# A change to a kernel

A Trainium2 kernel in raw Bass. Each change is traced through the code before it is run; then its result is given, and at the end why.

## The inputs

The reference program's inputs, by name, type and shape:

~~~text
x: float32 [12500, 64]
src: int32 [400000]
dst: int32 [400000]
edge_attr_32: float32 [400000, 32]
L0_gnn_u: float32 [16, 32]
L0_gnn_W1: float32 [192, 64]
L0_gnn_b1: float32 [64]
L0_gnn_W2: float32 [160, 64]
L0_gnn_b2: float32 [64]
L1_gnn_W1: float32 [64, 64]
L1_gnn_b1: float32 [64]
L1_gnn_We1: float32 [32, 64]
L1_gnn_be1: float32 [64]
L1_gnn_bias1: float32 [64]
L1_gnn_W2: float32 [64, 64]
L1_gnn_b2: float32 [64]
L1_gnn_We2: float32 [32, 64]
L1_gnn_be2: float32 [64]
L1_gnn_bias2: float32 [64]
L1_gnn_g1: float32 [64]
L1_gnn_beta1: float32 [64]
L1_gnn_g2: float32 [64]
L1_gnn_beta2: float32 [64]
~~~

## The kernel

This version passes the check below. Parts that the changes do not touch are left out, as marked.

~~~python
import concourse.bass as bass
from concourse import mybir
from contextlib import ExitStack
N, E, P, F, C, G = 12500, 400000, 128, 64, 32, 32
TILES = E // P
S = 5
STEPS = TILES // S
NB = -(-N // P)
NPAD = NB * P
GB = 7
NG = NB // GB
GW = GB * F
REST = N - (NB - 1) * P
STACK = 3
W0 = F + C
CAT = F + C + 2
ROWS = 125
PER = TILES // ROWS
EPS = 1e-5
HALF = P // 2
WM = 16
MW = E // WM
MOB = -(-MW // P)
MC = 5
MZERO = MOB * P - 1
WA = 64
AW = E // WA
AOB = 50
AZERO = AOB * P - 1
AOP = AOB // 2
AB = AOB + NB
AP_ = AB // 2
UNITS = (STEPS + 1) // 2
CYCLE = 16
CU = CYCLE // 2
CYCLES = STEPS // CYCLE
BUILD = AP_ // 2
HOT = 8
BATCH = 4
PAIR_BATCHES = P // BATCH
QH = NB // 2
def build(nc, a, out):
    fp32, i32, bf16 = mybir.dt.float32, mybir.dt.int32, mybir.dt.bfloat16
    ALU, ACT, AX = mybir.AluOpType, mybir.ActivationFunctionType, mybir.AxisListType
    ctx = ExitStack()
    with ctx:
        def sb(name, shape, dt=fp32):
            return ctx.enter_context(nc.sbuf_tensor(name, shape, dt))
        def sem(name):
            return ctx.enter_context(nc.semaphore(name))
        def dram(name, shape, dt=fp32):
            return nc.dram_tensor(name, shape, dt).ap()
        b_tab = dram("b_tab", (NPAD, W0))
        a_tab = dram("a_tab", (NPAD, F))
        src_rows = dram("src_rows", (AW, WA), i32)
        q_tab = dram("q_tab", (E, W0))
# ... lines 57 to 61 left out
        along = sb("along", [P, P])
# ... lines 63 to 143 left out
        stage = arena(0, (2, 2, NB, P), bf16)
# ... lines 145 to 148 left out
        hot_lo = edge_area(0, (2, HOT, P), bf16)
        hot_hi = edge_area(2 * HOT * P * 2, (2, HOT, NB), bf16)
# ... lines 151 to 157 left out
        before, shift, wrap = (over_area(n * P * 4, (P,)) for n in range(3))
# ... lines 159 to 164 left out
        at = 50176
# ... lines 166 to 175 left out
        at = 87808
# ... lines 177 to 179 left out
        a_back = arena(at + 2560, (2, F))
        a_carry_in = arena(at + 3072, (2, F))
        cat = arena(at + 3584, (2, CAT))
        cat_t = arena(at + 4368, (2 * P,), fp32, CAT)
        pair_out = arena(at + 5392, (2, F))
        square = arena(at + 5904, (2, F))
        total = arena(at + 6416, (2 * F,))
        square_total = arena(at + 6928, (2 * F,))
        rest = arena(at + 7440, (2, F))
        shift_t = arena(at + 7952, (P,), fp32, F)
        gain_t = arena(at + 8464, (1,), fp32, F)
        last_sum = arena(0, (2 * GB, F))
        last_square = [arena(n * 2 * GW * 4, (2 * GB, F)) for n in (1, 2)]
        psum = ctx.enter_context(nc.psum_tensor("psum", [P, 8, 512], fp32))
        stat_ps = psum[:, 7, :]
        along_ps = psum[:, 6, 0:P]
        ends_ps = psum[:, 6, :]
        def wide_ps(h):
            return psum[:, 2 * h:2 * h + 2, :].rearrange("p h n -> p (h n)")
        glob_ps = psum[:, 5, :]
        weights_in = sem("weights_in")
        firsts_in = sem("firsts_in")
        xt_in = [sem(f"xt_in{h}") for h in range(2)]
        tile_rows_in = [sem(f"tile_rows_in{h}") for h in range(2)]
        a_out = [sem(f"a_out{h}") for h in range(2)]
        b_out = [sem(f"b_out{h}") for h in range(2)]
        src_in = sem("src_in")
        src_turned_made = sem("src_turned_made")
        src_out = sem("src_out")
        dst_in = sem("dst_in")
        dst_padded = sem("dst_padded")
# ... lines 211 to 245 left out
        hot_made = sem("hot_made")
        built = sem("built")
        kept = sem("kept")
        adj_out = [sem(f"adj_out{h}") for h in range(2)]
# ... lines 250 to 312 left out
        class Count:
            def __init__(self, engine, own):
                self.engine, self.own, self.base, self.n = engine, own, 0, 0
            def note(self, ins):
                ins.then_inc(self.own, 1)
                self.n += 1
            def wait(self):
                self.engine.wait_ge(self.own, self.base + self.n)
            def link(self, ins):
                self.note(ins)
                self.wait()
        def wait(engine, on, value):
            if not isinstance(value, int) or value > 0:
                engine.wait_ge(on, value)
        def over(row, shape, axis):
            return row.unsqueeze(axis).to_broadcast(shape)
        def some(at, n):
            return slice(at, at + n) if isinstance(at, int) else bass.ds(at, n)
        def counted_loop(engine, count, begin, end, body):
            before_n = count.n
            body(begin)
            per = count.n - before_n
            origin = count.n
            with engine.Fori(begin + 1, end) as i:
                count.base, count.n = i * per + (origin - (begin + 1) * per), 0
                body(i)
            assert count.n == per, (count.n, per)
            count.base, count.n = 0, origin + (end - begin - 1) * per
        def first_pair(l):
            return (pair_out if l == 0 else conv[:, 0:2, :]).rearrange("p b f -> p (b f)")
        def last_pair(l):
            return (pair_out if l == 0 else conv[:, NB - 2:NB, :]).rearrange("p b f -> p (b f)")
        block = ctx.enter_context(nc.Block())
        @block.sync
        def _(sp):
# ... lines 348 to 369 left out
            for to, of in loads:
                sp.dma_start(to, of).then_inc(weights_in, 16)
            assert len(loads) == N_WEIGHTS
            def store_ab(g):
                h = g % 2
                at = slice(g * GB * P, (g + 1) * GB * P)
                sp.wait_ge(ab_kept, g + 1)
                sp.dma_start(b_tab[at, :].rearrange("(b p) f -> p b f", p=P), b_stage[:, h, :, :]).then_inc(b_out[h], 16)
                sp.dma_start(a_tab[at, :].rearrange("(b p) f -> p b f", p=P), a_stage[:, h, :, :]).then_inc(a_out[h], 16)
            def load_xt(to, g, used):
                if g >= 2:
                    sp.wait_ge(used, g - 1)
                sp.dma_start(to[0:F, g % 2, :], a["x_t"][:, g * GB * P:(g + 1) * GB * P]).then_inc(xt_in[g % 2], 16)
            for g in range(NG):
                load_xt(pre_xt, g, ab_done)
# ... lines 385 to 387 left out
            def load_unit(n0, us, one=False):
                k = slice(1, 2) if one else slice(0, 2)
                at = slice(0, 1) if one else some(n0, 2)
                sp.dma_start(index[:, us, k, :], a["src_steps"][at, :, :].rearrange("k p s -> p k s"))\
                    .then_inc(index_in[us], 16)
                sp.dma_start(eat[:, us, k, :, :], a["edge_t_steps"][at, :, :, :].rearrange("k c n e -> c k n e"))\
                    .then_inc(eat_in[us], 16)
            for u in range(3):
                load_unit(STEPS - 2 - 2 * u, u)
            sp.wait_ge(src_turned_made, 1)
            sp.dma_start(src_rows.rearrange("(q c) e -> q (c e)", q=ROWS),
                         src_turned.rearrange("p n s e -> p (n s e)")).then_inc(src_out, 16)
            sp.wait_ge(conts_kept, 1)
            sp.dma_start(m_cont[0:1], zero[0:1, 0:1]).then_inc(conts_out, 16)
            sp.dma_start(a_cont[0:1], zero[0:1, 0:1]).then_inc(conts_out, 16)
            sp.dma_start(m_cont[1:1 + NB * P].rearrange("(b p) -> b p", p=P), cont_t[:, 0, :]).then_inc(conts_out, 16)
            sp.dma_start(m_cont[1 + NB * P:1 + MOB * P].rearrange("(b p) -> b p", p=P), cont_t[:, 1, :]).then_inc(conts_out, 16)
            sp.dma_start(a_cont[1:1 + AOB * P].rearrange("(b p) -> b p", p=P), cont_t[0:AOB, 2, :]).then_inc(conts_out, 16)
            def store_pair(q, h):
                sp.wait_ge(kept, q * (2 * PAIR_BATCHES) + 2 * PAIR_BATCHES)
                for of in range(2):
                    sp.dma_start(adj[of][some(q, 1), :, :].rearrange("k p n -> (k p) n"),
                                 stage[:, h, of, :, :].rearrange("p n c -> p (n c)")).then_inc(adj_out[h], 16)
            q_windows = q_tab.rearrange("(w i) f -> w (i f)", i=WM)
            units_of = ((0, 1), (1, 2, 3), (3, 4), (4, 5, 6), (6, 7))
            def load_over(c, n):
                b = c * MC + n
                wait(sp, m_turned, b + (0 if n == 0 else -2 if n == 1 else -1))
                for uu in units_of[n]:
                    sp.wait_ge(q_out[uu % 4], (c * 2 + uu // 4) * 16 + 16)
                sp.nop(nofuse=True)
                sp.dma_start(over_win[n % 2].rearrange("p i f -> p (i f)"), q_windows[some(b * P, P), :])\
                    .then_inc(over_win_in[n], 16)
            def load_cont(b):
                wait(sp, m_scanned, b)
                sp.nop(nofuse=True)
                sp.dma_start(m_contb, m_cont[some(b * P, P)].partition_broadcast(W0)).then_inc(m_contb_in, 16)
            def store_carry(b):
                sp.wait_ge(m_back_kept, b + 1)
                sp.nop(nofuse=True)
                sp.dma_start(m_carry[some(b * P, P), :], m_back).then_inc(m_carry_out, 16)
            def over_unit(c, uu):
# ... lines 430 to 457 left out
            def tile_cycle(c, build_now, built_before):
                for uu in range(CU):
                    u, us = c * CU + uu, uu % 4
                    sp.wait_ge(added, u * 2 + 2)
                    sp.dma_start(q_tab.rearrange("(t p) f -> p t f", p=P)[:, some(u * (2 * S), 2 * S), :],
                                 rows[:, us, :, :, :].rearrange("p k s f -> p (k s) f")).then_inc(q_out[us], 16)
                    if not (isinstance(c, int) and c * CU + uu + 3 >= UNITS):
                        last_one = isinstance(c, int) and c * CU + uu + 3 == UNITS - 1
                        load_unit(c * -CYCLE + (STEPS - 2 - 2 * (uu + 3)), (uu + 3) % 4, last_one)
                    if uu == 4 and build_now:
                        store_pair(c * 2 - 2, 0)
                    if uu == 0 and built_before:
                        store_pair(c * 2 - 3, 1)
                    over_unit(c, uu)
# ... lines 472 to 494 left out
            for h in range(2):
                sp.wait_ge(a_out[h], 16 * NG // 2)
                sp.wait_ge(adj_out[h], 32 * BUILD)
            sp.dma_start(a_node[:, :, :], a_tab.rearrange("(b p) f -> p b f", p=P)).then_inc(a_node_in, 16)
            for u in range(4):
# ... lines 500 to 508 left out
                def load_contb(i, l=l):
                    if not (isinstance(i, int) and i == 0):
                        sp.wait_ge(a_scanned, i + l * AOP)
                    elif l == 0:
                        sp.wait_ge(x1_split, NG)
                    else:
                        sp.wait_ge(a_scanned, AOP)
                    sp.dma_start(a_contb[:, :], a_cont[some(i * (2 * P), 2 * P)].partition_broadcast(F))\
                        .then_inc(a_contb_in[l], 16)
                def load_adj(i, l=l):
                    for r in range(4):
                        if not (isinstance(i, int) and i == 0):
                            sp.wait_ge(adj_used[r], i + l * AP_)
                        elif l:
                            sp.wait_ge(adj_used[r], AP_)
                        sp.dma_start(ring[:, r, :, :].rearrange("p n c -> p (n c)"),
                                     adj[r // 2][some(i, 1), :, r % 2 * QH * P:(r % 2 + 1) * QH * P]
                                     .rearrange("k p n -> (k p) n")).then_inc(adj_in[r], 16)
# ... lines 527 to 545 left out
        def _(pool):
# ... lines 547 to 549 left out
            exact = dict(allow_small_or_imprecise_dtypes=True)
            nc.gpsimd.iota(along[:, :], pattern=[[1, P]], base=0, channel_multiplier=0, **exact).then_inc(consts, 1)
            nc.gpsimd.iota(node[:, :], pattern=[[P, NB]], base=0, channel_multiplier=1, **exact).then_inc(consts, 1)
            pool.wait_ge(pool_step, 6)
# ... lines 554 to 573 left out
            def gather_target(c, n):
                pool.wait_ge(over_target_made, c + 1)
                if not (isinstance(c, int) and c == 0):
                    pool.wait_ge(targeted, c * MC + (n + 1 - MC))
                pool.nop(nofuse=True)
                nc.gpsimd.indirect_dma_start(
                    a_w[:, n, :], None, a_tab[:, :],
                    bass.IndirectOffsetOnAxis(ap=over_target[:, n:n + 1], axis=0)).then_inc(a_w_in[n], 16)
            def gather_step(c, uu, k):
                us = uu % 4
                if k == 0:
                    use = c * 2 + uu // 4
                    if not (isinstance(use, int) and use == 0):
                        pool.wait_ge(q_out[us], use * 16)
                    pool.wait_ge(index_in[us], use * 16 + 16)
                    pool.nop(nofuse=True)
                for s in range(S):
                    nc.gpsimd.indirect_dma_start(
                        rows[:, us, k, S - 1 - s, :], None, b_tab[:, :],
                        bass.IndirectOffsetOnAxis(ap=index[:, us, 1 - k, s:s + 1], axis=0)).then_inc(rows_in[us][k], 16)
# ... lines 594 to 614 left out
            for h in range(2):
                pool.wait_ge(adj_out[h], 32 * BUILD)
            q_windows = q_tab.rearrange("(w i) f -> w (i f)", i=WM)
            for u in range(4):
                pool.wait_ge(q_out[u], 16 * len(range(u, UNITS, 4)))
            def gather_window(b):
                u = b % 4
                wait(pool, node_summed, b - 3 if b >= 4 else 0)
                nc.gpsimd.indirect_dma_start(
                    win[:, u, :, :].rearrange("p i f -> p (i f)"), None, q_windows,
                    bass.IndirectOffsetOnAxis(ap=m_window[:, b:b + 1], axis=0)).then_inc(win_got[u], 16)
            def gather_carry(b):
                g, q = b // GB, b % GB
                if g >= 2 and q == 0:
                    pool.wait_ge(agg_made, g - 1)
                nc.gpsimd.indirect_dma_start(
                    m_carry_in[:, g % 2, q, :], None, m_carry[:, :],
                    bass.IndirectOffsetOnAxis(ap=m_carried[:, b:b + 1], axis=0)).then_inc(m_carry_in_s[g % 2], 16)
# ... lines 633 to 639 left out
            for l in range(2):
                pool.wait_ge(a_carry_out[l], 16 * AOP)
                for i in range(NB // 2):
                    wait(pool, cat_made, i + l * (NB // 2))
                    for h in range(2):
                        b = 2 * i + h
# ... lines 646 to 654 left out
        def _(pe):
# ... lines 656 to 662 left out
            mm(stat_ps[:, 128:128 + NB], before[:, :], t[0][:, :], start=True, stop=True)
            mm(stat_ps[:, 256:256 + NB], ones[:, :], t[0][:, :], start=True, stop=True).then_inc(prefixed, 1)
            pe.wait_ge(weights_in, 16 * N_WEIGHTS)
            pe.wait_ge(globals_ready, 1)
            mm(glob_ps[:, 0:F], glob_b[:, :], w_glob[0][:, :], start=True, stop=True)
            mm(glob_ps[:, F:2 * F], glob_b[:, :], w_glob[1][:, :], start=True, stop=True).then_inc(globals_ps, 1)
            pe.wait_ge(globals_kept, 1)
            for g in range(NG):
# ... lines 671 to 688 left out
            pe.wait_ge(first_known, 1)
            mm(stat_ps[:, 0:NB], shift[:, :], first[:, 0:NB], start=True, stop=False)
            mm(stat_ps[:, 0:NB], wrap[:, :], first[:, 1:NB + 1], start=False, stop=True).then_inc(last_ps, 1)
            pe.wait_ge(ab_kept, NG)
            def before_add(c, j):
                uu, k = j // 2, j % 2
                us, half = uu % 4, k
                m = c * CYCLE + j
                use = c * 2 + uu // 4
                wait(pe, added, m - 1)
                if k == 0:
                    pe.wait_ge(eat_in[us], use * 16 + 16)
                pe.nop(nofuse=True)
                mm(psum[:, half, 2 * W0:5 * W0], eat[:, us, 1 - k, 0, :], w_edge[:, :], start=True, stop=True)
                mm(psum[:, half, 0:2 * W0], eat[0:2 * C, us, 1 - k, 1, :], w_edge[0:2 * C, W0:3 * W0], start=True, stop=True)\
                    .then_inc(pre_done, 1)
            def build_batches(c, j):
                for d in range(2):
                    n = j * 2 + d
                    s = (c - 1) * (2 * CYCLE) + n
                    pe.wait_ge(hot_made, s + 1)
                    for b in range(2):
                        r = s * 2 + b
                        bank = 2 + 2 * b
                        wait(pe, kept, r * 2 - 2)
                        pe.nop(nofuse=True)
                        for e in range(BATCH):
                            for h in range(2):
                                at = slice(h * HALF, (h + 1) * HALF)
                                one = mm(psum[:, bank + h, e * NB:(e + 1) * NB], hot_lo[at, d, b * BATCH + e, :],
                                         hot_hi[at, d, b * BATCH + e, :], start=True, stop=True)
                        one.then_inc(built, 1)
                    over_turn_at(c, j, d)
            def turn_codes():
                for n in range(2 * AP_):
                    g, q = n // 4, n % 4
                    if n % AP_ == 0:
                        pe.wait_ge(codes_made, n // AP_ + 1)
                    if q == 0 and g >= 2:
                        pe.wait_ge(codes_kept, g - 1)
                    of = (win_lo_f, win_hi_f)[n % 2][:, n // 2 * 2:n // 2 * 2 + 2, :].rearrange("p h e -> p (h e)")
                    one = nc.tensor.transpose(psum[:, 4 + g % 2, q * P:(q + 1) * P], of, ident[:, :])
                    if q == 3:
                        one.then_inc(codes_turned, 1)
                pe.wait_ge(codes_kept, AP_ // 2)
            def over_turn(b, n, part):
                if part == 0:
                    pe.wait_ge(halved, b + 1)
                    wait(pe, m_back_kept, b)
                    pe.nop(nofuse=True)
                for i in range(part * (WM // 4), (part + 1) * (WM // 4)):
                    one = mm(psum[0:W0, 7, 0:P], over_win[n % 2][:, i, :], ident[:, :], start=(i == 0), stop=(i == WM // 2 - 1))
                if part:
                    one.then_inc(m_turned, 1)
            def over_back(b):
                pe.wait_ge(m_scanned, b + 1)
                pe.nop(nofuse=True)
                nc.tensor.transpose(psum[:, 7, 256:256 + W0], m_run, ident[0:W0, 0:W0]).then_inc(m_backed, 1)
            def over_turn_at(c, j, part):
                if j in (2, 5):
                    if not (isinstance(c, int) and c == 0):
                        over_turn(c * MC - 2 + j // 5, 3 + j // 5, part)
                elif j in (8, 11, 14):
                    over_turn(c * MC + (j - 8) // 3, (j - 8) // 3, part)
            def over_back_at(c, j):
                b = c * MC
                if not (isinstance(c, int) and c == 0):
                    if j == 0:
                        over_back(b - 3)
                    elif j in (4, 7):
                        over_back(b - 2 + j // 7)
                if j in (10, 13):
                    over_back(b + (j - 10) // 3)
            def tile_cycle(c, build_now):
                for j in range(CYCLE):
                    if isinstance(c, int) and c * CYCLE + j + 2 >= STEPS:
                        pass
                    elif j + 2 < CYCLE:
                        before_add(c, j + 2)
                    else:
                        before_add(c + 1, j + 2 - CYCLE)
                    if isinstance(c, int) and c == 0 and j == 8:
                        turn_codes()
                    if build_now:
                        build_batches(c, j)
                    else:
                        over_turn_at(c, j, 0)
                        over_turn_at(c, j, 1)
                    over_back_at(c, j)
            before_add(0, 0)
            before_add(0, 1)
            tile_cycle(0, False)
            tile_cycle(1, True)
            with pe.Fori(2, BUILD + 1) as c:
                tile_cycle(c, True)
            tile_cycle(CYCLES - 1, False)
            pe.wait_ge(added, STEPS)
            pe.wait_ge(kept, 4 * PAIR_BATCHES * BUILD)
            over_back(MOB - 4)
            for b in range(MOB - 3, MOB):
                for part in range(2):
                    over_turn(b, b % MC, part)
                over_back(b)
            def node_sums(g):
                if g >= 2:
                    pe.wait_ge(agg_made, g - 1)
                for q in range(GB):
                    b = g * GB + q
                    pe.wait_ge(halved, MOB + b + 1)
                    for i in range(WM // 2):
                        one = mm(wide_ps(g % 2)[:, q * P:q * P + W0], ident[:, :], win[:, b % 4, i, :],
                                 start=(i == 0), stop=(i == WM // 2 - 1))
                    one.then_inc(node_summed, 1)
            def agg_turn(g):
                pe.wait_ge(agg_made, g + 1)
                if g >= 1:
                    pe.wait_ge(agg_t_made, g)
                for q in range(GB):
                    one = nc.tensor.transpose(wide_ps(2)[0:F, q * P:(q + 1) * P], n_sum[:, g % 2, q, 0:F], ident[:, :])
                one.then_inc(agg_turned, 1)
            def node_product(g):
                h = g % 2
                pe.wait_ge(agg_t_made, g + 1)
                if g >= 1:
                    pe.wait_ge(y_made, g)
                pe.wait_ge(xt_in[h], 16 * (NG // 2 + g // 2 + 1))
                for q in range(GB):
                    to = psum[:, 6, q * F:(q + 1) * F]
                    mm(to, agg_t[:, h, q * P:(q + 1) * P], w_2a[:, :], start=True, stop=False)
                    one = mm(to, xt[:, h, q * P:(q + 1) * P], w_2x[:, :], start=False, stop=True)
                one.then_inc(node0_out, 1)
# ... lines 820 to 823 left out
            for l in range(2):
# ... lines 825 to 841 left out
                def turn_out(i, l=l):
                    pe.wait_ge(reduced, i * 2 + 2 + l * (2 * AP_))
                    pe.nop(nofuse=True)
                    for h in range(2):
                        one = nc.tensor.transpose(psum[0:F, 2, h * P:(h + 1) * P], a_sum[:, h, :], ident[:, :])
                    one.then_inc(a_turned, 1)
                def turn_back(i, l=l):
                    pe.wait_ge(a_scanned, i + 1 + l * AOP)
                    if not (isinstance(i, int) and i == 0):
                        pe.wait_ge(a_back_kept, i + l * AOP)
                    pe.nop(nofuse=True)
                    for h in range(2):
                        one = nc.tensor.transpose(psum[:, 3, h * F:(h + 1) * F], a_run[:, h * P:(h + 1) * P],
                                                  ident[0:F, 0:F])
                    one.then_inc(a_backed, 1)
                def turn_cat(n, l=l):
                    pe.wait_ge(cat_made, n + 1 + l * (NB // 2))
                    for h in range(2):
                        one = nc.tensor.transpose(psum[0:CAT, 4, h * P:(h + 1) * P], cat[:, h, :], ident[:, :])
                    one.then_inc(cat_turned, 1)
                def product(n, l=l):
                    pe.wait_ge(cat_t_made, n + 1 + l * (NB // 2))
                    if not (isinstance(n, int) and n == 0):
                        pe.wait_ge(pair_made, n + l * (NB // 2))
                    for h in range(2):
                        one = mm(psum[:, 5, h * F:(h + 1) * F], cat_t[:, h * P:(h + 1) * P], w_cat[l][:, :],
                                 start=True, stop=True)
                    one.then_inc(node_out, 1)
                    if isinstance(n, int) and n == 0:
                        pe.wait_ge(first_kept, l + 1)
                        mm(stat_ps[:, 0:2 * F], ones[:, :], first_pair(l), start=True, stop=True).then_inc(guess_done, 1)
                def over_pair(i, l=l):
                    opens = isinstance(i, int) and i == 0
                    blocks(i, 0, False)
                    if not opens:
                        turn_out(i - 1)
                    blocks(i, 1, False)
                    if not opens:
                        turn_back(i - 1)
                def node_pair(i, l=l):
                    opens = isinstance(i, int) and i == AOP
                    blocks(i, 0, True)
                    if opens:
                        turn_out(i - 1)
                    else:
                        turn_cat(i - 1 - AOP)
                    blocks(i, 1, True)
                    if opens:
                        turn_back(i - 1)
                    else:
                        product(i - 1 - AOP)
# ... lines 893 to 904 left out
                mm(stat_ps[:, 2 * F:4 * F], ones[:, :], square_total, start=True, stop=False)
                mm(stat_ps[:, 3 * F:4 * F], unreal[:, :], square[:, 1, :], start=False, stop=True).then_inc(stat_done, 1)
                if l == 0:
                    pe.wait_ge(shift_known, 1)
                    nc.tensor.transpose(psum[0:F, 3, 0:P], gain[:, :], ident[:, :])
                    nc.tensor.transpose(psum[0:F, 3, P:2 * P], mean[:, :], ident[:, :]).then_inc(fold_turned, 1)
                    pe.wait_ge(fold_kept, 1)
                    mm(psum[:, 3, 2 * P:2 * P + F], shift_t, w_cat[1][0:F, :], start=True, stop=True).then_inc(fold_done, 1)
        @block.scalar
        def _(act):
# ... lines 915 to 930 left out
            for g in range(NG):
                h = g % 2
                of = wide_ps(h)[:, 0:GB * P].rearrange("p (q w) -> p q w", w=P)
                act.wait_ge(ab_done, g + 1)
                if g >= 2:
                    act.wait_ge(a_out[h], 16 * (g // 2))
                    act.wait_ge(b_out[h], 16 * (g // 2))
                copy(a_stage[:, h, :, :], of[:, :, 0:F])
                copy(b_stage[:, h, :, 0:F], of[:, :, F:P]).then_inc(ab_kept, 1)
            act.wait_ge(src_in, 16)
            copy(src_turned, src_nat.rearrange("p n e s -> p n s e")).then_inc(src_turned_made, 1)
            act.wait_ge(conts_turned, 1)
            copy(cont_t[:, 0:2, :].rearrange("p k e -> p (k e)"), glob_ps[0:NB, 0:2 * P])
            copy(cont_t[0:AOB, 2, :], glob_ps[0:AOB, 2 * P:3 * P]).then_inc(conts_kept, 1)
            def keep_batches(c, j):
                for d in range(2):
                    s = (c - 1) * (2 * CYCLE) + (j * 2 + d)
                    for b in range(2):
                        r = s * 2 + b
                        at = j * 4 + d * 2 + b
                        h2, column = at // PAIR_BATCHES, at % PAIR_BATCHES * BATCH
                        if column == 0 and not (isinstance(c, int) and c == 1):
                            act.wait_ge(adj_out[h2], c * 32 - 32)
                        act.wait_ge(built, r + 1)
                        for h in range(2):
                            copy(stage[:, h2, h, :, column:column + BATCH],
                                 psum[:, 2 + 2 * b + h, 0:BATCH * NB].rearrange("p (e n) -> p n e", n=NB)).then_inc(kept, 1)
            for g in range(AP_ // 2):
                act.wait_ge(codes_turned, g + 1)
                copy(codes[:, g * 4:(g + 1) * 4, :].rearrange("p k e -> p (k e)"), psum[:, 4 + g % 2, :]).then_inc(codes_kept, 1)
            def over_keep(b):
                act.wait_ge(m_backed, b + 1)
                if not (isinstance(b, int) and b == 0):
                    act.wait_ge(m_carry_out, b * 16)
                copy(m_back, psum[:, 7, 256:256 + W0]).then_inc(m_back_kept, 1)
            def over_step(c, j):
                b = c * MC
                if not (isinstance(c, int) and c == 0):
                    if j == 0:
                        over_keep(b - 3)
                    elif j in (4, 7):
                        over_keep(b - 2 + j // 7)
                if j in (10, 13):
                    over_keep(b + (j - 10) // 3)
            def keep_cycle(c, build_now=True):
                for j in range(CYCLE):
                    if build_now:
                        keep_batches(c, j)
                    over_step(c, j)
# ... lines 980 to 988 left out
            def root(g):
                act.wait_ge(var_made, g + 1)
                nc.scalar.activation(m7[:, 3, :], m7[:, 2, :], ACT.Sqrt, bias=eps[:, :], scale=1.0 / F).then_inc(dev_made, 1)
            for g in range(NG):
                act.wait_ge(agg_turned, g + 1)
                if g >= 2:
                    act.wait_ge(node0_out, g - 1)
                copy(agg_t[:, g % 2, :], wide_ps(2)[0:F, 0:GB * P]).then_inc(agg_t_made, 1)
                root(g)
            for l in range(2):
                def keep_carry(i, l=l):
                    act.wait_ge(a_backed, i + 1 + l * AOP)
                    if not (isinstance(i, int) and i == 0):
                        act.wait_ge(a_carry_out[l], i * 16)
                    copy(a_back[:, :, :].rearrange("p b f -> p (b f)"), psum[:, 3, 0:2 * F]).then_inc(a_back_kept, 1)
                    act.wait_ge(a_back_kept, i + 1 + l * AOP)
                    act.dma_start(a_carry[l][some(i * (2 * P), 2 * P), :].rearrange("(b p) f -> p b f", p=P), a_back[:, :, :])\
                        .then_inc(a_carry_out[l], 16)
                def keep_cat(n, l=l):
                    act.wait_ge(cat_turned, n + 1 + l * (NB // 2))
                    if not (isinstance(n, int) and n == 0):
                        act.wait_ge(node_out, n + l * (NB // 2))
                    copy(cat_t[:, :], psum[0:CAT, 4, 0:2 * P]).then_inc(cat_t_made, 1)
                keep_carry(0)
                with act.Fori(1, AOP) as i:
# ... lines 1014 to 1019 left out
            def last_root(i):
                pair = slice(i * 2 * GB, (i + 1) * 2 * GB)
                act.wait_ge(last_var_made, i + 1)
                nc.scalar.activation(t[3][:, pair], t[2][:, pair], ACT.Sqrt, bias=eps[:, :], scale=1.0 / F)\
                    .then_inc(last_dev_made, 1)
            def last_scale(i):
                act.wait_ge(last_recip_made, i + 1)
                for b in range(i * 2 * GB, (i + 1) * 2 * GB):
                    one = nc.scalar.activation(conv[:, b, :], conv[:, b, :], ACT.Copy, scale=t[4][:, b:b + 1])
                one.then_inc(final_made, 1)
            for i in range(NG // 2):
                pair = slice(i * 2 * GB, (i + 1) * 2 * GB)
                act.wait_ge(last_centred, i + 1)
                wait(act, last_var_made, i - 1)
                nc.scalar.activation(last_square[i % 2], conv[:, pair, :], ACT.Square).then_inc(last_squared, 1)
                if i == NG // 2 - 1:
# ... lines 1036 to 1041 left out
        def _(dve):
            V = nc.vector
# ... lines 1044 to 1046 left out
            def prefix():
                link(V.tensor_copy(t[1][:, :], stat_ps[:, 256:256 + NB]))
                link(V.tensor_tensor_scan(t[2][:, :], ones[:, 0:NB], t[1][:, :], 0.0, ALU.mult, ALU.add))
                link(V.tensor_tensor(t[3][:, :], t[2][:, :], t[1][:, :], ALU.subtract))
                link(V.tensor_tensor(t[3][:, :], t[3][:, :], stat_ps[:, 128:128 + NB], ALU.add))
# ... lines 1052 to 1059 left out
            dve.wait_ge(consts, N_CONSTS)
            count.wait()
            for n in range(STACK):
                one = V.tensor_copy(w_edge[n * C:(n + 1) * C, (2 - n) * W0 + F:(3 - n) * W0],
# ... lines 1064 to 1073 left out
            for of, n, w in ((m_dst, MW // P, WM), (a_dst, AW // P, WA)):
                link(V.tensor_scalar(of[:, n:, :].rearrange("p b i -> p (b i)"), along[:, 0:(of.shape[1] - n) * w], 0.0, -1.0, ALU.mult, ALU.add))
                note(V.tensor_scalar(of[:, n:, w - 1], along[:, 0:of.shape[1] - n], 0.0, -2.0, ALU.mult, ALU.add))
            count.wait()
            V.memset(m_ends[:, 0, MOB:MOB + 1], -1.0).then_inc(dst_padded, 1)
            V.memset(m_ends[:, 1, MOB:MOB + 1], -2.0)
# ... lines 1080 to 1096 left out
            for of, ends, n, w in ((m_dst, m_ends, MOB, WM), (a_dst, a_ends, AOB, WA)):
                note(V.tensor_copy(ends[:, 0, 0:n], of[:, :, 0]))
                note(V.tensor_copy(ends[:, 1, 0:n], of[:, :, w - 1]))
            count.wait()
            V.tensor_scalar(m_target[:, :], m_ends[:, 1, 0:MOB], 0.0, None, ALU.max).then_inc(ends_known, 1)
            note(V.tensor_tensor(m_mask[:, 0:MOB, :], m_dst, over(m_ends[:, 1, 0:MOB], [P, MOB, WM], 2), ALU.is_equal))
# ... lines 1103 to 1107 left out
            V.tensor_tensor(a_cont_p, ends_ps[:, 2 * MOB + AOB:2 * (MOB + AOB)], a_ends[:, 1, 0:AOB], ALU.is_equal)\
                .then_inc(conts_known, 1)
            count.wait()
            note(V.tensor_tensor(m_mask[:, 0:MOB, :], m_mask[:, 0:MOB, :], over(m_cond, [P, MOB, WM], 2), ALU.mult))
            note(V.tensor_tensor(a_mask[:, 0:AOB, :], a_mask[:, 0:AOB, :], over(a_cond, [P, AOB, WA], 2), ALU.mult))
            def compare(i):
                for h in range(2):
                    g = i * 2 + h
                    wait(dve, rows_compared, g)
                    dve.wait_ge(tile_rows_in[h], i * (16 * GB) + 16 * GB)
                    link(V.tensor_tensor(is_less, tile_rows[:, h, :, :],
                                         over(node[:, some(g * GB, GB)], [P, GB, P], 2), ALU.is_lt))
                    V.tensor_reduce(t[5][:, some(g * GB, GB)], is_less, AX.X, ALU.add).then_inc(rows_compared, 1)
# ... lines 1121 to 1128 left out
            def windows(w, shift_by, index_to, z, mask, at, part):
                link(V.tensor_scalar(index_to, whole[0][:, :], shift_by, None, ALU.arith_shift_right))
                link(V.tensor_copy(t[0][:, :], index_to))
                note(V.scalar_tensor_tensor(t[1][:, :], t[0][:, :], -float(w), first[:, 0:NB], ALU.mult, ALU.add))
                note(V.scalar_tensor_tensor(t[2][:, :], t[0][:, :], -float(w), last[:, :], ALU.mult, ALU.add))
                link(V.tensor_scalar(t[4][:, :], t[0][:, :], -1.0 - z, None, ALU.add))
                link(V.tensor_scalar(t[5][:, :], t[1][:, :], 0.0, None, ALU.is_lt))
                link(V.tensor_tensor(t[5][:, :], t[5][:, :], t[4][:, :], ALU.mult))
                note(V.tensor_scalar((m_carried if w == WM else a_carried)[:, :], t[5][:, :], float(z), None, ALU.add))
                wide = [P, NB, w]
                low = below[:, :, 0:w]
                slots = over(along[:, 0:w], wide, 1)
                note(V.tensor_tensor(mask[:, at:at + NB, :], slots, over(t[1][:, :], wide, 2), ALU.is_ge))
                link(V.tensor_tensor(low, slots, over(t[2][:, :], wide, 2), ALU.is_lt))
                V.tensor_tensor(mask[:, at:at + NB, :], mask[:, at:at + NB, :], low, ALU.mult).then_inc(masks_made, 1)
            def sources(index_in_i, index_f, to, n):
                link(V.tensor_scalar(whole[1][:, 0:n], index_in_i, 1, None, ALU.bitwise_and))
                link(V.scalar_tensor_tensor(t[5][:, 0:n], whole[1][:, 0:n], 2.0, index_f, ALU.mult, ALU.subtract))
                link(V.tensor_scalar(to, t[5][:, 0:n], float(AW - 2), 0.0, ALU.add, ALU.max))
            link(V.tensor_copy(win_i, node[:, 0:AOB]))
            sources(win_i, node[:, 0:AOB], a_source[:, 0:AOB], AOB)
            windows(WA, 6, tile_of[:, :], AZERO, a_mask, AOB, 0)
            sources(tile_of[:, :], t[0][:, :], a_source[:, AOB:AB], NB)
            dve.wait_ge(masks_made, 1)
            note(V.memset(m7[:, :, :], 0.0))
            count.wait()
            V.memset(mean[:, :], 0.0).then_inc(windows_known, 1)
            windows(WM, 4, m_window[:, :], MZERO, m_mask, MOB, 0)
            dve.wait_ge(masks_made, 2)
            count.wait()
            link(V.tensor_copy(along_ps, along[:, :]))
            def add_step(c, j):
                uu, k = j // 2, j % 2
                us = uu % 4
                m = c * CYCLE + j
                dve.wait_ge(pre_done, m + 1)
                dve.wait_ge(rows_in[us][k], (c * 2 + uu // 4) * (16 * S) + 16 * S)
                of = rows[:, us, k, :, :].rearrange("p s f -> p (s f)")
                V.tensor_tensor(of, psum[:, k, 0:S * W0], of, ALU.add).then_inc(added, 1)
            def make_hot(c, j, d):
                s = (c - 1) * (2 * CYCLE) + (j * 2 + d)
                wait(dve, built, s * 2 - 2)
                h2 = j // (CYCLE // 2)
                j0 = (j % (CYCLE // 2) * 2 + d) * HOT
                for to, lanes, n, of in ((hot_lo, along_ps, P, 0), (hot_hi, psum[:, 6, 1:NB + 1], NB, 1)):
                    code = codes[:, some(c * 4 + (h2 * 2 + of - 4), 1), j0:j0 + HOT].rearrange("p o e -> p (o e)")
                    one = V.tensor_tensor(to[:, d, :, :], over(lanes, [P, HOT, n], 1), over(code, [P, HOT, n], 2), ALU.is_equal)
                one.then_inc(hot_made, 1)
            def window_terms(k, it, mask, target):
                of, ea = it[:, :, 0:F], it[:, :, F:W0]
                V.tensor_tensor(of, of, over(target, [P, WM, F], 1), ALU.add).then_inc(targeted, 1)
                V.tensor_tensor(ea, ea, over(mask, [P, WM, C], 2), ALU.mult).then_inc(masked, 1)
                dve.wait_ge(targeted, k + 1)
                V.scalar_tensor_tensor(of, of, 0.0, over(mask, [P, WM, F], 2), ALU.max, ALU.mult).then_inc(relued, 1)
                dve.wait_ge(masked, k + 1)
                dve.wait_ge(relued, k + 1)
                n = WM // 2
                V.tensor_tensor(it[:, 0:n, :], it[:, 0:n, :], it[:, n:2 * n, :], ALU.add).then_inc(halved, 1)
            def over_target_of(c, n):
                if not (isinstance(c, int) and c == 0):
                    dve.wait_ge(a_w_in[MC - 1], c * 16)
                V.tensor_copy(over_target[:, 0:n], m_target[:, some(c * MC, n)]).then_inc(over_target_made, 1)
            def over_terms(c, n):
                b = c * MC + n
                dve.wait_ge(over_win_in[n], c * 16 + 16)
                dve.wait_ge(a_w_in[n], c * 16 + 16)
                window_terms(b, over_win[n % 2], m_mask[:, some(b, 1), :].rearrange("p o i -> p (o i)"), a_w[:, n, :])
            def over_scan(b):
                dve.wait_ge(m_turned, b + 1)
                dve.wait_ge(m_contb_in, b * 16 + 16)
                if not (isinstance(b, int) and b == 0):
                    dve.wait_ge(m_backed, b)
                    V.tensor_copy(carry[:, :], m_run[:, P - 1:P]).then_inc(carried_on, 1)
                    dve.wait_ge(carried_on, b)
                V.tensor_tensor_scan(m_run, m_contb, psum[0:W0, 7, 0:P], carry[:, 0:1], ALU.mult, ALU.add)\
                    .then_inc(m_scanned, 1)
# ... lines 1205 to 1219 left out
            def tile_cycle(c, build_now):
                for j in range(CYCLE):
                    if build_now:
                        make_hot(c, j, 0)
                    add_step(c, j)
                    if build_now:
                        make_hot(c, j, 1)
                    if isinstance(c, int) and c == 0 and j == 7:
                        dve.wait_ge(source_in, 16 * AB)
                        for n in range(2):
                            at = slice(n * AP_, (n + 1) * AP_)
                            note(V.tensor_scalar(win_hi[:, at, :], win_lo[:, at, :], 7, None, ALU.arith_shift_right))
                            link(V.tensor_scalar(win_lo[:, at, :], win_lo[:, at, :], P - 1, None, ALU.bitwise_and))
                            note(V.tensor_copy(win_lo_f[:, at, :], win_lo[:, at, :]))
                            count.wait()
                            V.scalar_tensor_tensor(win_hi_f[:, at, :], win_hi[:, at, :], 1.0, a_mask[:, at, :], ALU.add, ALU.mult)\
                                .then_inc(codes_made, 1)
                    over_step(c, j)
# ... lines 1238 to 1251 left out
            for h in range(2):
                dve.wait_ge(adj_out[h], 32 * BUILD)
            note(V.memset(xt[F:F + 1, :, :], 1.0))
            V.memset(edge_cat[:, :, C + 1:C + 2], 1.0)
            V.tensor_copy(edge_cat[:, :, C:C + 1], degree[:, :].unsqueeze(2))
            dve.wait_ge(a_node_in, 16)
            dve.wait_ge(xn_in, 16)
            def split(of, to):
                b0, b1, b2 = (to[:, :, n * F:(n + 1) * F] for n in range(3))
                return b0, b1, b2
            def node_terms(g):
                for q in range(GB):
                    b = g * GB + q
                    dve.wait_ge(win_got[b % 4], 16 * (b // 4 + 1))
                    window_terms(MOB + b, win[:, b % 4, :, :], m_mask[:, MOB + b, :], a_node[:, b, :])
            def node_sums(g):
                h = g % 2
                if g >= 2:
                    dve.wait_ge(agg_turned, g - 1)
                dve.wait_ge(m_carry_in_s[h], 16 * GB * (g // 2 + 1))
                dve.wait_ge(node_summed, (g + 1) * GB)
                blocks = slice(g * GB, (g + 1) * GB)
                sums = wide_ps(h)[:, 0:GB * P].rearrange("p (q w) -> p q w", w=P)
                note(V.tensor_tensor(edge_cat[:, blocks, 0:C], sums[:, :, F:W0], m_carry_in[:, h, :, F:W0], ALU.add))
                count.wait()
                V.tensor_tensor(n_sum[:, h, :, 0:F], sums[:, :, 0:F], m_carry_in[:, h, :, 0:F], ALU.add)\
                    .then_inc(agg_made, 1)
# ... lines 1279 to 1308 left out
            for l in range(2):
                def reduce_block(i, h, l=l):
                    dve.wait_ge(adj_used[2 * h + 1], i + 1 + l * AP_)
                    V.tensor_reduce(a_sum[:, h, :], psum[:, h, 0:3 * F].rearrange("p (k f) -> p f k", f=F), AX.X, ALU.add)\
                        .then_inc(reduced, 1)
# ... lines 1314 to 1329 left out
                def inputs_of(n, l=l):
# ... lines 1331 to 1340 left out
                    dve.wait_ge(reduced, i * 2 + 2 + l * (2 * AP_))
                    count.wait()
                    V.tensor_tensor(cat[:, :, 0:F], a_sum[:, :, :], a_carry_in[:, :, :], ALU.add).then_inc(cat_made, 1)
                def outputs_of(n, l=l):
# ... lines 1345 to 1377 left out
                def node_pair(n):
                    inputs_of(n)
                    if not (isinstance(n, int) and n == 0):
                        outputs_of(n - 1)
# ... lines 1382 to 1397 left out
                if l == 0:
# ... lines 1399 to 1401 left out
                    dve.wait_ge(fold_done, 1)
                    count.wait()
                    link(V.tensor_scalar(w_cat[1][0:F, :], w_cat[1][0:F, :], gain_t, None, ALU.mult))
                    V.tensor_tensor(w_cat[1][W0:CAT, :], w_cat[1][W0:CAT, :], psum[W0:CAT, 3, 2 * P:2 * P + F], ALU.add)\
                        .then_inc(folded, 1)
            def last_var(i):
                dve.wait_ge(last_squared, i + 1)
                V.tensor_reduce(t[2][:, i * 2 * GB:(i + 1) * 2 * GB], last_square[i % 2], AX.X, ALU.add)\
                    .then_inc(last_var_made, 1)
            def last_recip(i):
                pair = slice(i * 2 * GB, (i + 1) * 2 * GB)
                dve.wait_ge(last_dev_made, i + 1)
                V.reciprocal(t[4][:, pair], t[3][:, pair]).then_inc(last_recip_made, 1)
# ... lines 1415 to 1437 left out
N_CONSTS = 7
N_WEIGHTS = 28
def kernel(**inputs):
# ... lines 1441 to 1452 left out
    tiles = ea.reshape(TILES, P, C)[::-1].reshape(STEPS, S, P, C)
# ... lines 1454 to 1458 left out
    handles = {n: nc.dram_tensor(f"in_{n}", v.shape, mybir.dt.from_np(v.dtype), kind="ExternalInput").ap()
               for n, v in arrays.items()}
    out = nc.dram_tensor("out", (N, F), mybir.dt.float32, kind="ExternalOutput").ap()
# ... lines 1462 to 1465 left out
~~~

## The check

Each version is built for the chip and then run in the instruction-level simulator with its race detector on. The run must end, and the outputs must be finite and agree with the reference within bounds. A version can fail by a data race, a semaphore race, a deadlock, NaN or inf, wrong values, a read of memory that it has not written, or a refusal by the build. The simulator fills memory that was never written with NaN and refuses most reads of bytes that still belong to an earlier tile. The race detector takes semaphore waits and drains, with what follows from them, as order. Queue order serves between TensorE's matmuls and transposes, except in the row-tile case below; on another engine it does not order a compute instruction's write after an earlier compute instruction's read, whatever the distance. It also counts as data races, when nothing orders them, two engines on one PSUM bank and 32-partition quadrant, reads included; two matmuls from different row tiles of one tiling mode into one bank and quadrant; and two Pool instructions in which different Q7 cores both read or both write the same 16 partitions, the cores being counted from each operand's start partition. A wait on an engine's compute instruction covers its earlier compute instructions. Most reads of SBUF or PSUM bytes last written under another tensor's name are refused, padding included.

## Change 1, to the kernel above

~~~diff
--- before.py
+++ after.py
@@ -36,8 +36,10 @@
 CYCLES = STEPS // CYCLE
 BUILD = AP_ // 2
 HOT = 8
-BATCH = 4
+BATCH = 2
 PAIR_BATCHES = P // BATCH
+BANKS = 5
+CYCLE_BATCHES = 2 * PAIR_BATCHES
 QH = NB // 2
 def build(nc, a, out):
     fp32, i32, bf16 = mybir.dt.float32, mybir.dt.int32, mybir.dt.bfloat16
@@ -192,7 +194,6 @@
         last_square = [arena(n * 2 * GW * 4, (2 * GB, F)) for n in (1, 2)]
         psum = ctx.enter_context(nc.psum_tensor("psum", [P, 8, 512], fp32))
         stat_ps = psum[:, 7, :]
-        along_ps = psum[:, 6, 0:P]
         ends_ps = psum[:, 6, :]
         def wide_ps(h):
             return psum[:, 2 * h:2 * h + 2, :].rearrange("p h n -> p (h n)")
@@ -404,7 +405,7 @@
             sp.dma_start(m_cont[1 + NB * P:1 + MOB * P].rearrange("(b p) -> b p", p=P), cont_t[:, 1, :]).then_inc(conts_out, 16)
             sp.dma_start(a_cont[1:1 + AOB * P].rearrange("(b p) -> b p", p=P), cont_t[0:AOB, 2, :]).then_inc(conts_out, 16)
             def store_pair(q, h):
-                sp.wait_ge(kept, q * (2 * PAIR_BATCHES) + 2 * PAIR_BATCHES)
+                sp.wait_ge(kept, q * PAIR_BATCHES + PAIR_BATCHES)
                 for of in range(2):
                     sp.dma_start(adj[of][some(q, 1), :, :].rearrange("k p n -> (k p) n"),
                                  stage[:, h, of, :, :].rearrange("p n c -> p (n c)")).then_inc(adj_out[h], 16)
@@ -704,18 +705,20 @@
                     .then_inc(pre_done, 1)
             def build_batches(c, j):
                 for d in range(2):
-                    n = j * 2 + d
-                    s = (c - 1) * (2 * CYCLE) + n
-                    pe.wait_ge(hot_made, s + 1)
-                    for b in range(2):
-                        r = s * 2 + b
-                        bank = 2 + 2 * b
-                        wait(pe, kept, r * 2 - 2)
+                    pe.wait_ge(hot_made, (c - 1) * (2 * CYCLE) + (j * 2 + d) + 1)
+                    for b in range(4):
+                        n = j * 8 + d * 4 + b
+                        r = (c - 1) * CYCLE_BATCHES + n
+                        if n >= BANKS:
+                            pe.wait_ge(kept, r - BANKS + 1)
+                        elif n < CYCLE_BATCHES % BANKS and not (isinstance(c, int) and c == 1):
+                            pe.wait_ge(kept, r - CYCLE_BATCHES % BANKS + 1)
                         pe.nop(nofuse=True)
                         for e in range(BATCH):
                             for h in range(2):
                                 at = slice(h * HALF, (h + 1) * HALF)
-                                one = mm(psum[:, bank + h, e * NB:(e + 1) * NB], hot_lo[at, d, b * BATCH + e, :],
+                                to = (h * BATCH + e) * NB
+                                one = mm(psum[:, 2 + n % BANKS, to:to + NB], hot_lo[at, d, b * BATCH + e, :],
                                          hot_hi[at, d, b * BATCH + e, :], start=True, stop=True)
                         one.then_inc(built, 1)
                     over_turn_at(c, j, d)
@@ -783,7 +786,7 @@
                 tile_cycle(c, True)
             tile_cycle(CYCLES - 1, False)
             pe.wait_ge(added, STEPS)
-            pe.wait_ge(kept, 4 * PAIR_BATCHES * BUILD)
+            pe.wait_ge(kept, CYCLE_BATCHES * BUILD)
             over_back(MOB - 4)
             for b in range(MOB - 3, MOB):
                 for part in range(2):
@@ -943,18 +946,13 @@
             copy(cont_t[:, 0:2, :].rearrange("p k e -> p (k e)"), glob_ps[0:NB, 0:2 * P])
             copy(cont_t[0:AOB, 2, :], glob_ps[0:AOB, 2 * P:3 * P]).then_inc(conts_kept, 1)
             def keep_batches(c, j):
-                for d in range(2):
-                    s = (c - 1) * (2 * CYCLE) + (j * 2 + d)
-                    for b in range(2):
-                        r = s * 2 + b
-                        at = j * 4 + d * 2 + b
-                        h2, column = at // PAIR_BATCHES, at % PAIR_BATCHES * BATCH
-                        if column == 0 and not (isinstance(c, int) and c == 1):
-                            act.wait_ge(adj_out[h2], c * 32 - 32)
-                        act.wait_ge(built, r + 1)
-                        for h in range(2):
-                            copy(stage[:, h2, h, :, column:column + BATCH],
-                                 psum[:, 2 + 2 * b + h, 0:BATCH * NB].rearrange("p (e n) -> p n e", n=NB)).then_inc(kept, 1)
+                for n in range(j * 8, j * 8 + 8):
+                    h2, column = n // PAIR_BATCHES, n % PAIR_BATCHES * BATCH
+                    if column == 0 and not (isinstance(c, int) and c == 1):
+                        act.wait_ge(adj_out[h2], c * 32 - 32)
+                    act.wait_ge(built, (c - 1) * CYCLE_BATCHES + n + 1)
+                    copy(stage[:, h2, :, :, column:column + BATCH],
+                         psum[:, 2 + n % BANKS, 0:2 * BATCH * NB].rearrange("p (h e n) -> p h n e", h=2, n=NB)).then_inc(kept, 1)
             for g in range(AP_ // 2):
                 act.wait_ge(codes_turned, g + 1)
                 copy(codes[:, g * 4:(g + 1) * 4, :].rearrange("p k e -> p (k e)"), psum[:, 4 + g % 2, :]).then_inc(codes_kept, 1)
@@ -1156,7 +1154,6 @@
             windows(WM, 4, m_window[:, :], MZERO, m_mask, MOB, 0)
             dve.wait_ge(masks_made, 2)
             count.wait()
-            link(V.tensor_copy(along_ps, along[:, :]))
             def add_step(c, j):
                 uu, k = j // 2, j % 2
                 us = uu % 4
@@ -1167,10 +1164,10 @@
                 V.tensor_tensor(of, psum[:, k, 0:S * W0], of, ALU.add).then_inc(added, 1)
             def make_hot(c, j, d):
                 s = (c - 1) * (2 * CYCLE) + (j * 2 + d)
-                wait(dve, built, s * 2 - 2)
+                wait(dve, built, s * 4 - 4)
                 h2 = j // (CYCLE // 2)
                 j0 = (j % (CYCLE // 2) * 2 + d) * HOT
-                for to, lanes, n, of in ((hot_lo, along_ps, P, 0), (hot_hi, psum[:, 6, 1:NB + 1], NB, 1)):
+                for to, lanes, n, of in ((hot_lo, along[:, :], P, 0), (hot_hi, along[:, 1:NB + 1], NB, 1)):
                     code = codes[:, some(c * 4 + (h2 * 2 + of - 4), 1), j0:j0 + HOT].rearrange("p o e -> p (o e)")
                     one = V.tensor_tensor(to[:, d, :, :], over(lanes, [P, HOT, n], 1), over(code, [P, HOT, n], 2), ALU.is_equal)
                 one.then_inc(hot_made, 1)
~~~

### Trace

1. The hunks, in order.
- Constants: BATCH goes from 4 to 2, so PAIR_BATCHES = 64. New: BANKS = 5, CYCLE_BATCHES = 128.
- `along_ps` (PSUM bank 6) is removed.
- `store_pair`: the wait on `kept` becomes `q * 64 + 64`.
- `build_batches`: 4 batches per `d`, each with 4 matmuls into one bank `2 + n % 5` at columns `(h * BATCH + e) * NB`. New waits on `kept`. Banks 2 to 6.
- PE tail: `kept >= 128 * BUILD`.
- `keep_batches`: one copy per batch from bank `2 + n % 5` into `stage[:, h2, :, :, column:column + 2]`, one `kept` increment per batch.
- DVE: `link(V.tensor_copy(along_ps, along[:, :]))` is removed.
- `make_hot`: waits `built >= s * 4 - 4` and reads `along` from SBUF, writing `hot_lo` and `hot_hi`.

2. Constants. NB = 98, AB = 148, AP_ = 74, BUILD = 37, HALF = 64, HOT = 8, CYCLE = 16. Per cycle n runs over j*8 + d*4 + b = 0..127, which matches CYCLE_BATCHES. The index `b * BATCH + e` spans 0..7, inside HOT. The columns `to` are 0, 196 for e = 0 (h = 0, 1) and 98, 294 for e = 1. The highest column is 294 + 98 = 392, within the 512 of a bank. No shape fault here.

3. Counts of `built` and `kept`. Each is incremented 128 times a cycle, for 37 cycles, 4736 in all. The tail wait is 128 * 37 = 4736 and is met. Can `store_pair` fire early or late? `store_pair(c * 2 - 2, 0)` with c = 1 has q = 0 and waits 64, which covers batches 0..63, h2 = 0. `store_pair(c * 2 - 3, 1)` with c = 2 has q = 1 and waits 128, batches 64..127. With c = 37, q = 72 waits 4672 = 36 * 128 + 64. The values line up with the halves of `stage`.

4. Bank reuse against ACT's copies. Does PE overwrite a bank that ACT has not yet read?
- n >= 5: the previous user is batch r - 5, whose copy brings `kept` to r - 4, and the wait is `r - BANKS + 1` = r - 4. For c = 1, n = 5 (bank 2) waits 1, the copy of n = 0. For c = 37, n = 127, r = 4735, it waits 4731.
- 128 % 5 = 3. The last batches of a cycle are n = 123..127 in banks 5, 6, 2, 3, 4. Batch n = 0 (bank 2) follows old n = 125 = r - 3, and the wait is r - 2. The same distance holds for n = 1 and n = 2. For c = 2, n = 0, r = 128 waits 126, the copy of batch 125.
- n = 3 and n = 4 (banks 5 and 6) have no wait of their own. Their previous users are old n = 123 and 124, already covered by the wait for 126 at n = 0 on PE's queue.
- c = 1, n < 5: banks 4 and 5 were used by `turn_codes`, which ends with `pe.wait_ge(codes_kept, AP_ // 2)`. Bank 5's `glob_ps` copies on ACT precede the `codes_kept` increments, so that wait covers them.

PE and ACT are kept apart on each bank by these waits.

5. Bank 6 as a new matmul target. DVE reads it earlier as `ends_ps` (the `conts_known` instruction). PE's first write is c = 1, n = 4, after `pe.wait_ge(hot_made, 1)`, a wait on a later DVE instruction, which covers the earlier reads. After the build, `node_product` writes bank 6 behind `kept >= 4736`. Both ends are ordered.

6. `make_hot` overwriting `hot_lo[:, d]`. Slot d at step s was read by step s - 2, whose four batches end at `built` = (s - 1) * 4 = s*4 - 4. For s = 2 the wait is 4, for s = 33 it is 128, and for s = 0 or 1 it is skipped or trivially met. PE's wait `hot_made >= s + 1` is unchanged in value. No cycle arises from these waits: in `build_batches`, the batches of s - 2 wait on `hot_made` s - 1 and earlier `kept` values.

7. The moved read of `along`. It is written by `nc.gpsimd.iota(along[:, :], ...)` with `then_inc(consts, 1)`, and DVE has `dve.wait_ge(consts, N_CONSTS)` before. `along[:, 1:99]` lies inside 128 columns. Both SBUF inputs start at partition 0 as far as the printed slices show; the allocation of `codes` is left out. The removed `link` held only a wait for the copy itself, and the `count.wait()` above it stays. Later count waits are computed from `count.n` and shift with it.

8. ACT's copy. The source is `(h e n) -> p h n e` with column (h*2 + e)*98 + n, matching `to`. The destination `stage[:, h2, :, :, column:column + 2]` has shape [P, 2, 98, 2], the same, three free dims each. All 392 columns are written before `built`, since the increment sits on the last matmul and a wait on it covers earlier ones. The condition `column == 0` holds at n = 0 and n = 64, each waiting `adj_out[h2] >= c * 32 - 32`, two DMAs of 16 per cycle. The layout is right.

9. The matmuls inside one batch. Do two row tiles write one bank? The operands are `hot_lo[at, ...]` and `hot_hi[at, ...]` with `at = slice(h * HALF, (h + 1) * HALF)`. So h = 0 has K = 64 on partitions 0..63 and h = 1 has K = 64 on partitions 64..127. The Trainium skill, in "TensorE: Matmul & The Clock Gate", takes the row tile position from the operands' start partition, so these are row tiles 0 and 64 of one tiling mode. Before the change the output was `psum[:, bank + h, ...]`, one bank per row tile. Now both write `psum[:, 2 + n % BANKS, to:to + NB]`. The first batch, c = 1, j = 0, d = 0, b = 0, issues:
- e = 0, h = 0: bank 2, columns 0..97, rows 0..63;
- e = 0, h = 1: bank 2, columns 196..293, rows 64..127.

Each output spans all 128 partitions, so all four quadrants are shared. Between the two there is no wait and no drain. The `pe.nop(nofuse=True)` comes before the batch, and `then_inc(built, 1)` comes after the fourth matmul. The Trainium skill, in "PSUM — Partial Sum Buffer", states that different row tiles cannot access one bank at the same time, that software must synchronise them, and that such writes were measured to raise the collision error. Disjoint columns do not help, because the rule is per bank and quadrant. The check withholds queue order across row tiles and counts this pair as a data race.

10. The `first_mm` flags. Every matmul has `start=True, stop=True` and nothing accumulates, so clearing the bank's bits leaves the other columns' data intact. No wrong value comes from this.

11. Weighing. Steps 2 to 8 and 10 close: counts, bank rotation, operand shapes and the `along` read hold. Step 9 gives a fault that depends on no schedule. It occurs at the second matmul of the first built batch in cycle 1, where row tiles 0 and 64 write bank 2 with nothing ordering them. No build refusal shows in the printed lines. The forecast is a data race, reported as a PSUM bank conflict between row tiles.

Verdict before the run: it fails with a data race (chance of passing: 3 in 100).

### Result

The version failed with a data race.

~~~text
PsumBankConflict: PSUM bank conflict (core 0): PE WRITE(psum) and the earlier PE WRITE(psum) both use PSUM bank 2, partitions 0-31, and nothing orders them: the earlier instruction is PE instruction #353 and engine PE is only synchronized with PE instructions through #348. PSUM collision: two Tensor Engine matmuls from different row tiles (stationary operands at SBUF partitions 0 and 64, tiling mode 64x128) write the same PSUM bank quadrant (partitions 0-127 and 0-127) without ordering. The PE array runs different row tiles of one tiling mode concurrently; on trn2 this is NRT error 1004 (PSUM_COLLISION) at 4 or more fp32 columns per matmul and silently wrong sums at 1-2 columns.
Prior Instruction I-4328 :  PE Matmult out=[dt.float32@psum_set+1024:[[4096, 128], [1, 98]]] in=[dt.bfloat16@edge_area_set+2048:[[6688, 64], [1, 98]], dt.bfloat16@edge_area_set:[[6688, 64], [1, 128]]] start_tensor_calc=True stop_tensor_calc=True tile_size=(64, 128) tile_position=(0, 0) 
Current Instruction I-4329 :  PE Matmult out=[dt.float32@psum_set+1220:[[4096, 128], [1, 98]]] in=[dt.bfloat16@edge_area_set+430080:[[6688, 64], [1, 98]], dt.bfloat16@edge_area_set+428032:[[6688, 64], [1, 128]]] start_tensor_calc=True stop_tensor_calc=True tile_size=(64, 128) tile_position=(64, 0) 
~~~

## Trying a fix

Step 9 found this fault. The message's pair is `Prior Instruction I-4328` at `tile_position=(0, 0)` and I-4329 at (64, 0): e = 0 with h = 0 and h = 1, at bytes 1024 and 1220 of the bf16-free PSUM row, both in bank 2. The repair tried here gives the two row tiles of a batch different banks.

~~~diff
--- before.py
+++ after.py
@@ -37,6 +37,6 @@
 BUILD = AP_ // 2
 HOT = 8
-BATCH = 2
-PAIR_BATCHES = P // BATCH
+BATCH = 4
+PAIR_BATCHES = 2 * P // BATCH
 BANKS = 5
 CYCLE_BATCHES = 2 * PAIR_BATCHES
@@ -707,19 +707,19 @@
                 for d in range(2):
                     pe.wait_ge(hot_made, (c - 1) * (2 * CYCLE) + (j * 2 + d) + 1)
-                    for b in range(4):
-                        n = j * 8 + d * 4 + b
+                    for b in range(2):
+                        n = j * 8 + d * 4 + b * 2
                         r = (c - 1) * CYCLE_BATCHES + n
-                        if n >= BANKS:
-                            pe.wait_ge(kept, r - BANKS + 1)
-                        elif n < CYCLE_BATCHES % BANKS and not (isinstance(c, int) and c == 1):
-                            pe.wait_ge(kept, r - CYCLE_BATCHES % BANKS + 1)
+                        if n + 1 >= BANKS:
+                            pe.wait_ge(kept, r - BANKS + 2)
+                        elif not (isinstance(c, int) and c == 1):
+                            pe.wait_ge(kept, r - 1 - n // 2)
                         pe.nop(nofuse=True)
                         for e in range(BATCH):
                             for h in range(2):
                                 at = slice(h * HALF, (h + 1) * HALF)
-                                to = (h * BATCH + e) * NB
-                                one = mm(psum[:, 2 + n % BANKS, to:to + NB], hot_lo[at, d, b * BATCH + e, :],
+                                one = mm(psum[:, 2 + (n + h) % BANKS, e * NB:(e + 1) * NB], hot_lo[at, d, b * BATCH + e, :],
                                          hot_hi[at, d, b * BATCH + e, :], start=True, stop=True)
-                        one.then_inc(built, 1)
+                                if e == BATCH - 1:
+                                    one.then_inc(built, 1)
                     over_turn_at(c, j, d)
             def turn_codes():
@@ -948,10 +948,10 @@
             def keep_batches(c, j):
                 for n in range(j * 8, j * 8 + 8):
-                    h2, column = n // PAIR_BATCHES, n % PAIR_BATCHES * BATCH
+                    h2, h, column = n // PAIR_BATCHES, n % 2, n % PAIR_BATCHES // 2 * BATCH
                     if column == 0 and not (isinstance(c, int) and c == 1):
                         act.wait_ge(adj_out[h2], c * 32 - 32)
                     act.wait_ge(built, (c - 1) * CYCLE_BATCHES + n + 1)
-                    copy(stage[:, h2, :, :, column:column + BATCH],
-                         psum[:, 2 + n % BANKS, 0:2 * BATCH * NB].rearrange("p (h e n) -> p h n e", h=2, n=NB)).then_inc(kept, 1)
+                    copy(stage[:, h2, h, :, column:column + BATCH],
+                         psum[:, 2 + n % BANKS, 0:BATCH * NB].rearrange("p (e n) -> p n e", n=NB)).then_inc(kept, 1)
             for g in range(AP_ // 2):
                 act.wait_ge(codes_turned, g + 1)
~~~

Each bank now holds four entries of one row tile, and five banks still rotate with one copy each. `built` and `kept` stay at 128 a cycle. When a bank changes row tile, the wait on `kept` orders it through the ACT copy, which waited on `built`. The new risks are the waits taken for two banks at once: n = 0 needs batches 125 and 126, n = 2 needs 127, and n = 4 needs the new batch 0. All are already issued, so no cycle arises. A fault in left-out lines remains possible. Chance of passing: 89 in 100.

The patched version passed the check.

The run confirms the cure: each bank holds the output of one row tile at a time, and the five-bank rotation and the SBUF read of `along` stay. Only the simulator ran it, not a chip. The cause's "bytes 1024 and 1220" is false: they are fp32 element offsets. The patch gives up `BATCH = 2` and the one copy that took both halves. Both row tiles also wait for both banks of a pair. No hunk was tested alone.

## Why change 1 failed

Step 9 has the deciding rule, from the Trainium skill's page "PSUM — Partial Sum Buffer": different row tiles must not access one bank at once, and software must synchronise them. Before the change `bank + h` protected these lines.

A chip would be harmed: that page reports error 1004 from 4 fp32 columns per matmul, and these write 98 (not run on a chip).

The trace in hindsight. Step 9 decided it, with the right cause. One number is false: step 2 says "The highest column is 294 + 98 = 392"; the highest is 391, which changes nothing. Step 7 rested on the left-out allocation of `codes` and said so; step 5 did not see the left-out writer of `ends_ps`. The patched version keeps the SBUF read of `along`, `built >= s * 4 - 4`, and bank 6, so the simulator accepts what steps 5 to 7 closed. The bank waits of step 4 were rewritten for two banks at a time, and the one-copy layout of step 8 was not run to a pass. The runs showed no second fault.

To carry over. When a change repacks matmul outputs into PSUM banks, list each matmul's operand start partition beside its bank: two matmuls from different row tiles of one tiling mode that write the same 32-partition quadrants need different banks or a semaphore wait or drain that orders them, and disjoint columns do not suffice.
